# A change to a kernel

A Trainium2 kernel in raw Bass. Each change is traced through the code before it is run; then its result is given, and at the end why.

## The inputs

From the reference program:

~~~python
kernel_name = 'mk_vit_tower_d1_tok_img256_r4_82d0b5'
~~~

The reference program's inputs, by name, type and shape:

~~~text
x: float32 [128, 64, 75, 3]
L0_tok_A: float32 [75, 75]
L0_tok_W0: float32 [3, 128]
L0_tok_b0: float32 [128]
L0_tok_g0: float32 [128]
L0_tok_be0: float32 [128]
L0_tok_m0: float32 [128]
L0_tok_v0: float32 [128]
L0_tok_W1: float32 [128, 128]
L0_tok_b1: float32 [128]
L0_tok_g1: float32 [128]
L0_tok_be1: float32 [128]
L0_tok_m1: float32 [128]
L0_tok_v1: float32 [128]
L0_tok_W2: float32 [128, 64]
L0_tok_b2: float32 [64]
L0_tok_g2: float32 [64]
L0_tok_be2: float32 [64]
L0_tok_m2: float32 [64]
L0_tok_v2: float32 [64]
L0_attn_Wq: float32 [64, 64]
L0_attn_Wk: float32 [64, 64]
L0_attn_Wv: float32 [64, 64]
L0_attn_Wo: float32 [64, 64]
L0_ffn_Wg: float32 [64, 8]
L0_ffn_bg: float32 [8]
L0_ffn_W1: float32 [8, 64, 256]
L0_ffn_b1: float32 [8, 256]
L0_ffn_W2: float32 [8, 256, 64]
L0_ffn_b2: float32 [8, 64]
~~~

## The kernel

This version passes the check below.

~~~python
from contextlib import ExitStack
import numpy as np
import concourse.bass as bass
from concourse import mybir
F32 = mybir.dt.float32
F16 = mybir.dt.float16
U32 = mybir.dt.uint32
ALU = mybir.AluOpType
ACT = mybir.ActivationFunctionType
X = mybir.AxisListType.X
P = 128
EPS = 1e-5
B, T, V, CIN = 128, 64, 75, 3
C = 128
D = 64
E, H = 8, 256
TOKENS = B * T
FRAMES = 5
BLOCK = 125
BLOCKS = FRAMES * V // BLOCK
GROUP = FRAMES * V
GROUPS = 8
HALF = GROUPS // 2 * FRAMES
STEP = 2 * HALF
ITERS = -(-TOKENS // STEP)
PADDED = ITERS * STEP
XCOLS = 2 * CIN * HALF
XLOADS = 10
YROWS = 4 * CIN + 2
SPANS = [[(0, 75, 0, 0), (75, 50, 0, 1)],
         [(0, 25, 50, 0), (25, 75, 0, 1), (100, 25, 0, 2)],
         [(0, 50, 25, 0), (50, 75, 0, 1)]]
FIRST_FRAME = [0, 1, 3]
ABASE = [0, 2 * V, 5 * V]
ACOLS = 7 * V
YTOP, HTOP, ATOP = 2.0 ** 8, 2.0 ** 14, 2.0 ** 14
TINY = 2.0 ** -60
SLACK = 1.001
TILE = 128
QUAD = 4
QTOK = QUAD * TILE
QUADS = TOKENS // QTOK
TILES = TOKENS // TILE
CHUNKS = 2 * E
SPARE = 4
DVE_HIGH = [0, 4, 7, 9, 13]
ACT_HIGH = [e for e in range(CHUNKS) if e not in DVE_HIGH]
XTOP = 2.0 ** 10
def build(nc, dram, out):
    ctx = ExitStack()
    with ctx:
        def sb(name, shape, dt=F32):
            return ctx.enter_context(nc.sbuf_tensor(name, shape, dt))
        def sem(name):
            return ctx.enter_context(nc.semaphore(name))
        bank = [ctx.enter_context(nc.psum_tensor(f"bank{n}", [P, 512], F32)) for n in range(8)]
        xs = sb("xs", [P, PADDED * CIN])
        hbar = sb("hbar", [P, PADDED])
        ident = sb("ident", [P, P])
        ident16 = sb("ident16", [P, P], F16)
        causal = sb("causal", [P, P])
        iota8 = sb("iota8", [P, E])
        at32 = sb("at32", [V, V])
        a32 = sb("a32", [V, V])
        w0t = sb("w0t", [P, CIN])
        bn0 = sb("bn0", [P, 5])
        bn1 = sb("bn1", [P, 5])
        bn1row = sb("bn1row", [P, 5, C])
        bn2row = sb("bn2row", [P, 5, D])
        w1 = sb("w1", [P, C])
        w2 = sb("w2", [P, D])
        wq = sb("wq", [D, D])
        wk = sb("wk", [D, D])
        wv = sb("wv", [D, D])
        wot = sb("wot", [D, D])
        wg = sb("wg", [D + 1, E])
        ew1 = sb("ew1", [P, E * H])
        eb1 = sb("eb1", [P, CHUNKS])
        ew2 = sb("ew2", [P, CHUNKS * D])
        eb2 = sb("eb2", [E * E, E * D])
        stat = sb("stat", [P, 2])
        top = sb("top", [P, 2])
        wstat = sb("wstat", [P, 3])
        wtop = sb("wtop", [P, 3])
        xmax = sb("xmax", [P, XLOADS])
        col = sb("col", [P, 40])
        w4 = sb("w4", [P, 4])
        w4hi = sb("w4hi", [P, 4], F16)
        w4lo = sb("w4lo", [P, 4], F16)
        w0cols = sb("w0cols", [P, YROWS], F16)
        w0x = sb("w0x", [YROWS, C], F16)
        ascaled = sb("ascaled", [V, V])
        ahi = sb("ahi", [V, V], F16)
        alo = sb("alo", [V, V], F16)
        ablkhi = sb("ablkhi", [P, ACOLS], F16)
        ablklo = sb("ablklo", [P, ACOLS], F16)
        vareps = sb("vareps", [P, 2 + C + D])
        root = sb("root", [P, 2 + C + D])
        newton = sb("newton", [P, 2 + C + D])
        g1row = sb("g1row", [P, C])
        w1s = sb("w1s", [P, C])
        g2row = sb("g2row", [P, D])
        w2s = sb("w2s", [P, D])
        ones = sb("ones", [P, P])
        abar = sb("abar", [P, FRAMES, V])
        corr = sb("corr", [P, P])
        bias2 = sb("bias2", [P, D])
        mqk = sb("mqk", [D, D])
        nvo = sb("nvo", [D, D])
        xcur = sb("xcur", [V, XCOLS])
        yhi = sb("yhi", [XCOLS, V], F16)
        ylo = sb("ylo", [XCOLS, V], F16)
        yt = sb("yt", [YROWS, STEP * V], F16)
        h0hi = sb("h0hi", [BLOCK, 2, BLOCKS * C], F16)
        h0lo = sb("h0lo", [BLOCK, 2, BLOCKS * C], F16)
        pt = sb("pt", [P, 2, GROUP])
        q = sb("q", [P, 2, GROUP])
        at = 0
        def again(cols, rows=P):
            nonlocal at
            view = xs[0:rows, at:at + cols]
            at += cols
            return view
        h2all = again(TILES * D)
        xn2t = again(TOKENS // 2).bitcast(F16)
        hb = again(QTOK)
        hs = again(QUAD * D)
        bn = again(QUAD * 6)
        mv = again(QUAD * 2)
        ve = again(QUAD)
        rstd = again(QUAD)
        nt = again(QUAD)
        xn = again(QUAD * D)
        xnt = again(QTOK, D)
        st = again(QTOK, D)
        vo = again(QUAD * D)
        attn = again(QTOK)
        h2 = again(QUAD * D)
        xn2 = again(QUAD * 2 * D)
        xn2q = again(QTOK, D + 1)
        gl = again(QUAD * E)
        mx = again(QUAD * 8)
        mi = again(QUAD * 8).bitcast(U32)
        best = again(TILES * 2)
        which = again(TILES * 2)
        gap = again(TILES)
        egap = again(TILES)
        prob = again(2 * TILES)
        den = again(TILES)
        hit = again(TILES * E)
        wd = again(TILES * E)
        wds = again(TILES * E)
        w1hi = again(E * H // 2).bitcast(F16)
        w1lo = again(E * H // 2).bitcast(F16)
        w2hi = again(CHUNKS * D // 2).bitcast(F16)
        w2lo = again(CHUNKS * D // 2).bitcast(F16)
        wdt = again(2 * TILE, E * E)
        gelu = again(SPARE * QTOK)
        ghi = again(SPARE * QTOK // 2).bitcast(F16)
        glo = again(SPARE * QTOK // 2).bitcast(F16)
        ycomb = again(QUAD * E * D)
        osum = again(QUAD * D)
        ofin = again(QUAD * D)
        assert at <= PADDED * CIN
        s_par = sem("s_par")
        s_late = sem("s_late")
        x_in = [sem(f"x_in{n}") for n in range(XLOADS)]
        s_chain = sem("s_chain")
        s_stat = sem("s_stat")
        s_top = sem("s_top")
        s_asplit = sem("s_asplit")
        s_ablk = sem("s_ablk")
        s_w0c = sem("s_w0c")
        s_w0t = sem("s_w0t")
        s_w0x = sem("s_w0x")
        s_ones = sem("s_ones")
        s_abar = sem("s_abar")
        s_set = sem("s_set")
        s_var = sem("s_var")
        s_root = sem("s_root")
        s_corr = sem("s_corr")
        s_mmset = sem("s_mmset")
        s_ready = sem("s_ready")
        s_alone = sem("s_alone")
        xcur_in = sem("xcur_in")
        y_mm = sem("y_mm")
        y_hi_done = sem("y_hi_done")
        y_split = sem("y_split")
        yt_in = [sem("yt_in_a"), sem("yt_in_b")]
        l0_done = sem("l0_done")
        hi_done = sem("hi_done")
        split_done = sem("split_done")
        a_done = sem("a_done")
        p_copied = sem("p_copied")
        w1_done = sem("w1_done")
        q_done = sem("q_done")
        q_free = sem("q_free")
        hb_in = sem("hb_in")
        b_h = sem("b_h")
        b_dve = sem("b_dve")
        b_var = sem("b_var")
        b_root = sem("b_root")
        b_xn = sem("b_xn")
        b_xt = sem("b_xt")
        b_xtc = sem("b_xtc")
        b_s = sem("b_s")
        b_vo = sem("b_vo")
        b_sc = sem("b_sc")
        b_voc = sem("b_voc")
        b_lg = sem("b_lg")
        b_at = sem("b_at")
        b_cx = sem("b_cx")
        b_h2 = sem("b_h2")
        b_xn2 = sem("b_xn2")
        b_x2t = sem("b_x2t")
        b_x2c = sem("b_x2c")
        b_x2h = sem("b_x2h")
        b_x2l = sem("b_x2l")
        b_gate = sem("b_gate")
        b_top = sem("b_top")
        s_onerow = sem("s_onerow")
        c_gap = sem("c_gap")
        c_exp = sem("c_exp")
        c_dve = sem("c_dve")
        c_wd = sem("c_wd")
        s_wstat = sem("s_wstat")
        s_wtop = sem("s_wtop")
        w_t = sem("w_t")
        w_tc = sem("w_tc")
        b2_done = sem("b2_done")
        b2_used = sem("b2_used")
        z_done = sem("z_done")
        z_act = sem("z_act")
        g_hi = sem("g_hi")
        g_dvehi = sem("g_dvehi")
        g_lo = sem("g_lo")
        y_prod = sem("y_prod")
        y_used = sem("y_used")
        d_dve = sem("d_dve")
        o_done = sem("o_done")
        o_out = [sem("o_out_a"), sem("o_out_b")]
        block = ctx.enter_context(nc.Block())
        def alone(eng, semaphore, value):
            eng.wait_ge(semaphore, value)
            eng.sem_inc(s_alone, 1)
        names = ["g0", "beta0", "wsum", "absb", "yb", "pyb", "sx", "isx", "pra", "sa", "isa", "bound", "pb",
                 "t", "it", "wscale", "rs", "g1", "beta1", "nbeta1", "absum", "ipyb", "ipra", "ipb", "isx2", "tmp",
                 "p1", "s1", "isz", "p2", "s2", "gb", "pg", "sg", "isy"]
        cols = {n: col[:, k:k + 1] for k, n in enumerate(names)}
        SMALL = [(ident, "ident"), (at32, "at"), (a32, "a"), (w0t, "w0t"), (bn0, "bn0"), (bn1, "bn1"), (w1, "w1")]
        LATE = [(causal, "causal"), (iota8, "iota8"), (w2, "w2"), (wq, "wq"), (wk, "wk"), (wv, "wv"), (wot, "wot"),
                (wg, "wg"), (eb1, "eb1"), (ew2, "ew2"), (eb2, "eb2")]
        @block.sync
        def _(sp):
            for t, name in SMALL:
                sp.dma_start(t[:, :], dram[name]).then_inc(s_par, 16)
            sp.dma_start(bn1row[:, :, :], dram["bn1t"].partition_broadcast(P)).then_inc(s_par, 16)
            sp.dma_start(bn2row[:, :, :], dram["bn2t"].partition_broadcast(P)).then_inc(s_par, 16)
            per = PADDED * CIN // XLOADS
            for n in range(XLOADS):
                sp.dma_start(xs[0:V, n * per:(n + 1) * per], dram["x"][:, n * per:(n + 1) * per]).then_inc(x_in[n], 16)
            for t, name in LATE:
                sp.dma_start(t[:, :], dram[name]).then_inc(s_late, 16)
            for k in range(2):
                sp.dma_start(ew1[k * D:k * D + D, :], dram["ew1"]).then_inc(s_late, 16)
            sp.wait_ge(s_asplit, 3)
            for b in range(BLOCKS):
                for row, rows, node, frame in SPANS[b]:
                    c0 = ABASE[b] + frame * V
                    for dst, src in ((ablkhi, ahi), (ablklo, alo)):
                        sp.dma_start(dst[row:row + rows, c0:c0 + V], src[node:node + rows, :]).then_inc(s_ablk, 16)
            def load_y(half):
                for k, part in enumerate((yhi, yhi, ylo, ylo)):
                    sp.dma_start(yt[CIN * k:CIN * k + CIN, half * HALF * V:(half + 1) * HALF * V],
                                 part[half * CIN * HALF:(half + 1) * CIN * HALF, :]).then_inc(yt_in[half], 16)
            sp.wait_ge(y_split, 1)
            load_y(0)
            load_y(1)
            with sp.Fori(0, ITERS - 1) as i:
                sp.wait_ge(y_split, i + 2)
                sp.wait_ge(l0_done, i * GROUPS + GROUPS // 2)
                load_y(0)
                sp.wait_ge(l0_done, i * GROUPS + GROUPS)
                load_y(1)
            with sp.Fori(0, QUADS) as j:
                for h in range(2):
                    sp.wait_ge(o_done, 2 * j + h + 1)
                    src = ofin[:, h * 2 * D:(h + 1) * 2 * D].rearrange("p (t d) -> p t d", t=2)
                    sp.dma_start(out[bass.ds(j * QUAD + 2 * h, 2), :, :].rearrange("t p d -> p t d"), src)\
                      .then_inc(o_out[h], 16)
            sp.wait_ge(o_out[0], 16 + 16 * QUADS)
            sp.wait_ge(o_out[1], 16 + 16 * QUADS)
        @block.gpsimd
        def _(pool):
            pool.wait_ge(s_stat, 1)
            pool.partition_all_reduce(top[:, :], stat[:, :], P, bass.bass_isa.ReduceOp.max).then_inc(s_top, 1)
            pool.tensor_copy(xcur[:, :], xs[0:V, 0:XCOLS]).then_inc(xcur_in, 1)
            with pool.Fori(0, ITERS - 1) as i:
                pool.wait_ge(y_mm, i + 1)
                pool.tensor_copy(xcur[:, :], xs[0:V, bass.ds(i * XCOLS + XCOLS, XCOLS)]).then_inc(xcur_in, 1)
            pool.wait_ge(s_wstat, 1)
            pool.partition_all_reduce(wtop[:, :], wstat[:, :], P, bass.bass_isa.ReduceOp.max).then_inc(s_wtop, 1)
        @block.scalar
        def _(act):
            def y_high(i):
                act.wait_ge(y_mm, i + 1)
                act.activation(yhi[:, :], bank[6][0:XCOLS, 0:V], ACT.Copy, scale=cols["sx"][0:XCOLS, :])\
                   .then_inc(y_hi_done, 1)
            def h0_high(G, s):
                act.wait_ge(l0_done, G + 1)
                act.activation(h0hi[:, s % 2, :], bank[s % 2][0:BLOCK, 0:BLOCKS * C], ACT.Relu).then_inc(hi_done, 1)
            def p_copy(G, s):
                act.wait_ge(a_done, G + 1)
                act.activation(pt[:, s % 2, :], bank[2 + s % 2][:, 0:GROUP], ACT.Copy).then_inc(p_copied, 1)
            act.wait_ge(s_var, 1)
            act.activation(root[:, :], vareps[:, :], ACT.Sqrt).then_inc(s_root, 1)
            act.wait_ge(s_set, 1)
            y_high(0)
            h0_high(0, 0)
            h0_high(1, 1)
            p_copy(0, 0)
            h0_high(2, 2)
            def body(i, last=False):
                for s in range(GROUPS):
                    G = i * GROUPS + s
                    if not (last and s + 1 >= GROUPS):
                        act.wait_ge(w1_done, G + 1)
                        p_copy(G + 1, s + 1)
                    if not (last and s + 3 >= GROUPS):
                        h0_high(G + 3, s + 3)
                    if s == 0 and not last:
                        act.wait_ge(yt_in[0], 64 * (i + 1))
                        act.wait_ge(yt_in[1], 64 * (i + 1))
                        y_high(i + 1)
            with act.Fori(0, ITERS - 1) as i:
                body(i)
            body(ITERS - 1, last=True)
            act.wait_ge(q_free, 2 + ITERS * GROUPS)
            with act.Fori(0, QUADS) as j:
                act.wait_ge(b_h, j + 1)
                act.activation(hb, hbar[:, bass.ds(j * QTOK, QTOK)], ACT.Copy).then_inc(hb_in, 1)
                act.wait_ge(b_var, 2 * j + 1)
                act.activation(rstd, ve, ACT.Sqrt).then_inc(b_root, 1)
                act.wait_ge(b_xt, j + 1)
                act.activation(xnt, bank[1][0:D, :], ACT.Copy).then_inc(b_xtc, 1)
                act.wait_ge(b_s, j + 1)
                act.activation(st, bank[2][0:D, :], ACT.Copy).then_inc(b_sc, 1)
                act.wait_ge(b_var, 2 * j + 2)
                act.activation(rstd, ve, ACT.Sqrt).then_inc(b_root, 1)
                act.wait_ge(b_x2t, j + 1)
                act.wait_ge(b_gate, j + 1)
                act.wait_ge(s_onerow, 1)
                act.activation(xn2q[0:D, :], bank[6][0:D, :], ACT.Copy).then_inc(b_x2c, 1)
                act.activation(xn2t[:, bass.ds(j * QTOK, QTOK)], bank[6][:, :], ACT.Copy, scale=XTOP)\
                   .then_inc(b_x2h, 1)
            act.wait_ge(c_gap, 1)
            act.activation(egap, gap, ACT.Exp).then_inc(c_exp, 1)
            for k in range(TILES // E):
                act.wait_ge(w_t, k + 1)
                if k >= 2:
                    act.wait_ge(b2_done, k - 1)
                act.activation(wdt[:, (k % 2) * TILE:(k % 2 + 1) * TILE], bank[k % 2][0:E * E, 0:TILE], ACT.Copy)\
                   .then_inc(w_tc, 1)
            buf = lambda e: slice(e % SPARE * QTOK, (e % SPARE + 1) * QTOK)
            def gelu_of(n, e):
                act.wait_ge(z_done, n + 1)
                act.wait_ge(g_lo, n + 1)
                act.activation(gelu[:, buf(e)], bank[e % SPARE][:, :], ACT.Gelu, scale=cols["isz"],
                               bias=eb1[:, e:e + 1]).then_inc(z_act, 1)
            def gelu_high(n, e):
                act.wait_ge(z_act, SPARE + n + 1)
                act.wait_ge(y_prod, n + 1)
                act.activation(ghi[:, buf(e)], gelu[:, buf(e)], ACT.Copy, scale=cols["sg"]).then_inc(g_hi, 1)
            with act.Fori(0, QUADS) as j:
                for e in range(CHUNKS):
                    gelu_of(j * CHUNKS + e, e)
                    if e > 0 and e - 1 not in DVE_HIGH:
                        gelu_high(j * CHUNKS + e - 1, e - 1)
                gelu_high(j * CHUNKS + CHUNKS - 1, CHUNKS - 1)
        @block.vector
        def _(v):
            links = [0]
            def link(ins):
                links[0] += 1
                ins.then_inc(s_chain, 1)
                v.wait_ge(s_chain, links[0])
            c = cols
            v.memset(ones[:, :], 1.0).then_inc(s_ones, 1)
            v.memset(ablkhi[:, :], 0.0).then_inc(s_asplit, 1)
            v.memset(ablklo[:, :], 0.0).then_inc(s_asplit, 1)
            v.sem_inc(q_done, 2)
            v.sem_inc(q_free, 2)
            v.sem_inc(y_used, 2)
            v.sem_inc(z_act, SPARE)
            v.sem_inc(g_lo, SPARE)
            v.sem_inc(y_prod, SPARE)
            v.sem_inc(b_x2l, 1)
            v.sem_inc(w1_done, 1)
            v.sem_inc(b_h, 1)
            v.sem_inc(b_gate, 1)
            v.sem_inc(o_out[0], 16)
            v.sem_inc(o_out[1], 16)
            link(v.memset(yt[:, :], 1.0))
            link(v.memset(stat[:, :], 0.0))
            v.wait_ge(s_par, 16 * (len(SMALL) + 2))
            link(v.tensor_copy(ident16[:, :], ident[:, :]))
            link(v.tensor_reduce(stat[0:V, 1:2], a32[:, :], X, ALU.add, apply_absolute_value=True))
            for k, var in ((0, bn0[:, 4:5]), (1, bn1[:, 4:5])):
                link(v.tensor_scalar(vareps[:, k:k + 1], var, EPS, None, ALU.add))
            link(v.tensor_scalar(vareps[:, 2:2 + C], bn1row[:, 4, :], EPS, None, ALU.add))
            v.tensor_scalar(vareps[:, 2 + C:], bn2row[:, 4, :], EPS, None, ALU.add).then_inc(s_var, 1)
            v.wait_ge(s_root, 1)
            link(v.reciprocal(root[:, :], root[:, :]))
            link(v.scalar_tensor_tensor(newton[:, :], root[:, :], -0.5, root[:, :], ALU.mult, ALU.mult))
            link(v.tensor_tensor(newton[:, :], newton[:, :], vareps[:, :], ALU.mult))
            link(v.scalar_tensor_tensor(root[:, :], newton[:, :], 1.5, root[:, :], ALU.add, ALU.mult))
            def batchnorm(b, inverse, gain, beta):
                link(v.tensor_tensor(gain, inverse, b[1], ALU.mult))
                if beta is not None:
                    link(v.tensor_tensor(beta, b[0], b[3], ALU.subtract))
                    link(v.tensor_tensor(beta, beta, gain, ALU.mult))
                    link(v.tensor_tensor(beta, beta, b[2], ALU.add))
            batchnorm([bn0[:, k:k + 1] for k in range(5)], root[:, 0:1], c["g0"], c["beta0"])
            batchnorm([bn1[:, k:k + 1] for k in range(5)], root[:, 1:2], c["g1"], c["beta1"])
            batchnorm([bn1row[:, k, :] for k in range(5)], root[:, 2:2 + C], g1row[:, :], None)
            batchnorm([bn2row[:, k, :] for k in range(5)], root[:, 2 + C:], g2row[:, :], bias2[:, :])
            link(v.tensor_scalar(c["nbeta1"], c["beta1"], -1.0, None, ALU.mult))
            link(v.tensor_scalar(w4[:, 0:CIN], w0t[:, :], c["g0"], None, ALU.mult))
            link(v.tensor_reduce(c["wsum"], w4[:, 0:CIN], X, ALU.add, apply_absolute_value=True))
            link(v.tensor_reduce(c["absb"], c["beta0"], X, ALU.add, apply_absolute_value=True))
            per = PADDED * CIN // XLOADS
            for n in range(XLOADS):
                v.wait_ge(x_in[n], 16)
                link(v.tensor_reduce(xmax[0:V, n:n + 1], xs[0:V, n * per:(n + 1) * per], X, ALU.max,
                                     apply_absolute_value=True))
            v.tensor_reduce(stat[0:V, 0:1], xmax[0:V, :], X, ALU.max).then_inc(s_stat, 1)
            v.wait_ge(s_top, 1)
            def power_of_two(dst, src):
                link(v.tensor_scalar(dst, src, TINY, None, ALU.max))
                link(v.tensor_single_scalar(dst.bitcast(U32), dst.bitcast(U32), 0x7F800000, ALU.bitwise_and))
            power_of_two(c["pra"], top[:, 1:2])
            link(v.reciprocal(c["ipra"], c["pra"]))
            link(v.tensor_scalar(c["sa"], c["ipra"], ATOP, None, ALU.mult))
            link(v.tensor_scalar(ascaled[:, :], at32[:, :], c["sa"][0:V, :], None, ALU.mult))
            link(v.tensor_copy(ahi[:, :], ascaled[:, :]))
            v.tensor_tensor(alo[:, :], ascaled[:, :], ahi[:, :], ALU.subtract).then_inc(s_asplit, 1)
            link(v.tensor_tensor(c["yb"], top[:, 0:1], top[:, 1:2], ALU.mult))
            link(v.tensor_scalar(c["yb"], c["yb"], SLACK, None, ALU.mult))
            power_of_two(c["pyb"], c["yb"])
            link(v.reciprocal(c["ipyb"], c["pyb"]))
            link(v.tensor_scalar(c["sx"], c["ipyb"], YTOP, None, ALU.mult))
            link(v.tensor_scalar(c["isx"], c["pyb"], 1.0 / YTOP, None, ALU.mult))
            link(v.scalar_tensor_tensor(c["bound"], c["wsum"], c["yb"], c["absb"], ALU.mult, ALU.add))
            link(v.tensor_scalar(c["bound"], c["bound"], SLACK, None, ALU.mult))
            power_of_two(c["pb"], c["bound"])
            link(v.reciprocal(c["ipb"], c["pb"]))
            link(v.tensor_scalar(c["t"], c["ipb"], HTOP, None, ALU.mult))
            link(v.tensor_tensor(c["wscale"], c["t"], c["isx"], ALU.mult))
            link(v.tensor_scalar(w4[:, 0:CIN], w4[:, 0:CIN], c["wscale"], None, ALU.mult))
            link(v.tensor_tensor(w4[:, 3:4], c["beta0"], c["t"], ALU.mult))
            link(v.tensor_copy(w4hi[:, :], w4[:, :]))
            link(v.tensor_tensor(w4lo[:, :], w4[:, :], w4hi[:, :], ALU.subtract))
            for k, part in enumerate((w4hi, w4lo, w4hi, w4lo)):
                link(v.tensor_copy(w0cols[:, CIN * k:CIN * k + CIN], part[:, 0:CIN]))
            link(v.tensor_copy(w0cols[:, 12:13], w4hi[:, 3:4]))
            v.tensor_copy(w0cols[:, 13:14], w4lo[:, 3:4]).then_inc(s_w0c, 1)
            link(v.tensor_scalar(c["it"], c["pb"], 1.0 / HTOP, None, ALU.mult))
            link(v.tensor_scalar(c["isa"], c["pra"], 1.0 / ATOP, None, ALU.mult))
            link(v.tensor_tensor(c["rs"], c["it"], c["isa"], ALU.mult))
            link(v.scalar_tensor_tensor(w1s[:, :], w1[:, :], c["rs"], g1row[:, :], ALU.mult, ALU.mult))
            v.wait_ge(s_w0t, 1)
            v.tensor_copy(w0x[:, :], bank[7][0:YROWS, 0:C // 2].bitcast(F16)).then_inc(s_w0x, 1)
            v.wait_ge(s_abar, 1)
            for k in range(FRAMES):
                link(v.tensor_scalar(abar[:, k, :], bank[5][:, 0:V], 1.0 / V, None, ALU.mult))
            v.sem_inc(s_set, 1)
            def y_low(i):
                v.wait_ge(y_hi_done, i + 1)
                v.scalar_tensor_tensor(ylo[:, :], bank[6][0:XCOLS, 0:V], c["sx"][0:XCOLS, :], yhi[:, :],
                                       ALU.mult, ALU.subtract).then_inc(y_split, 1)
            def h0_low(G, s):
                v.wait_ge(hi_done, G + 1)
                v.scalar_tensor_tensor(h0lo[:, s % 2, :], bank[s % 2][0:BLOCK, 0:BLOCKS * C], 0.0, h0hi[:, s % 2, :],
                                       ALU.max, ALU.subtract).then_inc(split_done, 1)
            y_low(0)
            h0_low(0, 0)
            h0_low(1, 1)
            h0_low(2, 2)
            def body(i, last=False):
                for s in range(GROUPS):
                    G = i * GROUPS + s
                    v.wait_ge(w1_done, G + 2)
                    v.wait_ge(q_free, G + 1)
                    v.scalar_tensor_tensor(q[:, s % 2, :], bank[4 + s % 2][:, 0:GROUP], c["nbeta1"],
                                           abar[:, :, :].rearrange("p f u -> p (f u)"), ALU.max, ALU.mult)\
                     .then_inc(q_done, 1)
                    if not (last and s + 3 >= GROUPS):
                        h0_low(G + 3, s + 3)
                    v.wait_ge(q_done, G + 3)
                    v.tensor_reduce(hbar[:, bass.ds(i * STEP + s * FRAMES, FRAMES)],
                                    q[:, s % 2, :].rearrange("p (f u) -> p f u", u=V), X, ALU.add).then_inc(q_free, 1)
                    if s == 0 and not last:
                        y_low(i + 1)
            with v.Fori(0, ITERS - 1) as i:
                body(i)
            body(ITERS - 1, last=True)
            v.wait_ge(s_late, 16 * (len(LATE) + 2))
            link(v.tensor_tensor(w2s[:, :], w2[:, :], g2row[:, :], ALU.mult))
            link(v.tensor_reduce(c["absum"], abar[:, 0, :], X, ALU.add))
            link(v.tensor_tensor(c["tmp"], c["absum"], c["beta1"], ALU.mult))
            v.tensor_scalar(corr[:, :], ones[:, :], c["tmp"], None, ALU.mult).then_inc(s_corr, 1)
            v.wait_ge(s_mmset, 1)
            link(v.tensor_tensor(bias2[:, :], bias2[:, :], bank[7][:, 0:D], ALU.add))
            link(v.tensor_copy(mqk[:, :], bank[7][0:D, D:2 * D]))
            link(v.tensor_copy(nvo[:, :], bank[7][0:D, 2 * D:3 * D]))
            v.sem_inc(s_ready, 1)
            v.memset(xn2q[D:D + 1, :], 1.0).then_inc(s_onerow, 1)
            v.wait_ge(q_free, 2 + ITERS * GROUPS)
            v.wait_ge(s_onerow, 1)
            link(v.tensor_reduce(wstat[:, 0:1], ew1[:, :], X, ALU.max, apply_absolute_value=True))
            link(v.tensor_reduce(wstat[:, 1:2], ew2[:, :], X, ALU.max, apply_absolute_value=True))
            v.tensor_reduce(wstat[:, 2:3], eb1[:, :], X, ALU.max, apply_absolute_value=True).then_inc(s_wstat, 1)
            v.wait_ge(s_wtop, 1)
            for w, hi, lo, k, p, scale in ((ew1, w1hi, w1lo, 0, "p1", "s1"), (ew2, w2hi, w2lo, 1, "p2", "s2")):
                power_of_two(c[p], wtop[:, k:k + 1])
                link(v.reciprocal(c[scale], c[p]))
                link(v.tensor_scalar(c[scale], c[scale], HTOP, None, ALU.mult))
                link(v.tensor_scalar(w[:, :], w[:, :], c[scale], None, ALU.mult))
                link(v.tensor_copy(hi, w[:, :]))
                link(v.tensor_tensor(lo, w[:, :], hi, ALU.subtract))
            link(v.tensor_scalar(c["isz"], c["p1"], 1.0 / (HTOP * XTOP), None, ALU.mult))
            link(v.scalar_tensor_tensor(c["gb"], wtop[:, 0:1], float(D) * 1.01, wtop[:, 2:3], ALU.mult, ALU.add))
            power_of_two(c["pg"], c["gb"])
            link(v.reciprocal(c["sg"], c["pg"]))
            link(v.tensor_scalar(c["sg"], c["sg"], HTOP, None, ALU.mult))
            link(v.tensor_scalar(c["isy"], c["pg"], 1.0 / HTOP, None, ALU.mult))
            link(v.scalar_tensor_tensor(c["isy"], c["isy"], 1.0 / HTOP, c["p2"], ALU.mult, ALU.mult))
            def norm(j, which_norm, base, k, dst, src, copies=1):
                for t in range(QUAD):
                    v.bn_stats(bn[:, 6 * t:6 * t + 6], src[:, t * D:(t + 1) * D]).then_inc(b_dve, 1)
                alone(v, b_dve, base + k + QUAD)
                for t in range(QUAD):
                    v.bn_aggr(mv[:, 2 * t:2 * t + 2], bn[:, 6 * t:6 * t + 6]).then_inc(b_dve, 1)
                v.wait_ge(b_dve, base + k + 2 * QUAD)
                v.tensor_scalar(ve, mv.rearrange("p (t s) -> p t s", s=2)[:, :, 1], EPS, None, ALU.add).then_inc(b_var, 1)
                v.wait_ge(b_root, 2 * j + which_norm + 1)
                v.reciprocal(rstd, rstd).then_inc(b_dve, 1)
                k += 2 * QUAD + 1
                v.wait_ge(b_dve, base + k)
                v.scalar_tensor_tensor(nt, rstd, -0.5, rstd, ALU.mult, ALU.mult).then_inc(b_dve, 1)
                k += 1
                v.wait_ge(b_dve, base + k)
                v.tensor_tensor(nt, nt, ve, ALU.mult).then_inc(b_dve, 1)
                k += 1
                v.wait_ge(b_dve, base + k)
                v.scalar_tensor_tensor(rstd, nt, 1.5, rstd, ALU.add, ALU.mult).then_inc(b_dve, 1)
                k += 1
                v.wait_ge(b_dve, base + k)
                for t in range(QUAD):
                    to, by = dst[:, t * copies * D:(t + 1) * copies * D], src[:, t * D:(t + 1) * D]
                    if copies > 1:
                        to = to.rearrange("p (k d) -> p k d", k=copies)
                        by = by.unsqueeze(1).broadcast_to([P, copies, D])
                    last = v.tensor_scalar(to, by, mv[:, 2 * t:2 * t + 1], rstd[:, t:t + 1], ALU.subtract, ALU.mult)
                    if t < QUAD - 1:
                        last.then_inc(b_dve, 1)
                return last, k + QUAD - 1
            STEPS = 1 + 2 * (3 * QUAD + 3) + 1 + 1 + 2 * QUAD
            with v.Fori(0, QUADS) as j:
                base = j * STEPS
                v.wait_ge(b_h, j + 2)
                v.tensor_tensor(hs.rearrange("p (t d) -> p t d", t=QUAD),
                                bank[0][:, 0:QUAD * D].rearrange("p (t d) -> p t d", t=QUAD),
                                bias2[:, :].unsqueeze(1).broadcast_to([P, QUAD, D]), ALU.add).then_inc(b_dve, 1)
                v.wait_ge(b_dve, base + 1)
                last, k = norm(j, 0, base, 1, xn, hs)
                last.then_inc(b_xn, 1)
                v.wait_ge(b_vo, j + 1)
                v.tensor_copy(vo, bank[3][:, 0:QUAD * D]).then_inc(b_voc, 1)
                v.wait_ge(b_lg, j + 1)
                v.scalar_tensor_tensor(attn.rearrange("p (t l) -> p t l", t=QUAD),
                                       bank[4][:, :].rearrange("p (t l) -> p t l", t=QUAD), 0.0,
                                       causal[:, :].unsqueeze(1).broadcast_to([P, QUAD, TILE]), ALU.max, ALU.mult)\
                 .then_inc(b_at, 1)
                v.wait_ge(b_cx, j + 1)
                v.tensor_tensor(h2, hs, bank[5][:, 0:QUAD * D], ALU.add).then_inc(b_dve, 1)
                k += 1
                v.wait_ge(b_dve, base + k)
                v.tensor_copy(h2all[:, bass.ds(j * QUAD * D, QUAD * D)], h2).then_inc(b_h2, 1)
                last, k = norm(j, 1, base, k, xn2, h2, copies=2)
                last.then_inc(b_xn2, 1)
                v.wait_ge(b_x2h, j + 1)
                low = xn2t[D:2 * D, bass.ds(j * QTOK, QTOK)]
                v.scalar_tensor_tensor(low, bank[6][D:2 * D, :], XTOP, low, ALU.mult, ALU.subtract).then_inc(b_x2l, 1)
                v.wait_ge(b_gate, j + 2)
                v.tensor_copy(gl, bank[7][:, 0:QUAD * E]).then_inc(b_dve, 1)
                k += 1
                alone(v, b_dve, base + k)
                for t in range(QUAD):
                    v.max(mx[:, 8 * t:8 * t + 8], gl[:, E * t:E * t + E]).then_inc(b_dve, 1)
                    k += 1
                alone(v, b_dve, base + k)
                for t in range(QUAD):
                    v.max_index(mi[:, 8 * t:8 * t + 8], mx[:, 8 * t:8 * t + 8], gl[:, E * t:E * t + E]).then_inc(b_dve, 1)
                    k += 1
                v.wait_ge(b_dve, base + k)
                first = lambda a: a.rearrange("p (t k) -> p t k", k=8)[:, :, 0:2]
                v.tensor_copy(best[:, bass.ds(j * QUAD * 2, QUAD * 2)].rearrange("p (t k) -> p t k", k=2), first(mx))\
                 .then_inc(b_top, 1)
                v.tensor_copy(which[:, bass.ds(j * QUAD * 2, QUAD * 2)].rearrange("p (t k) -> p t k", k=2), first(mi))\
                 .then_inc(b_top, 1)
                v.wait_ge(b_top, 2 * j + 2)
                v.wait_ge(b_h2, j + 1)
                assert k == STEPS
            n = [0]
            def step(ins):
                n[0] += 1
                ins.then_inc(c_dve, 1)
                v.wait_ge(c_dve, n[0])
            pair = best.rearrange("p (t k) -> p t k", k=2)
            v.tensor_tensor(gap, pair[:, :, 1], pair[:, :, 0], ALU.subtract).then_inc(c_gap, 1)
            v.wait_ge(c_exp, 1)
            step(v.tensor_scalar(den, egap, 1.0, None, ALU.add))
            step(v.reciprocal(prob[:, 0:TILES], den))
            step(v.tensor_tensor(prob[:, TILES:2 * TILES], prob[:, 0:TILES], egap, ALU.mult))
            wd3 = wd.rearrange("p (t e) -> p t e", e=E)
            hit3 = hit.rearrange("p (t e) -> p t e", e=E)
            expert = iota8[:, :].unsqueeze(1).broadcast_to([P, TILES, E])
            chosen = which.rearrange("p (t k) -> p t k", k=2)
            for k, dst in enumerate((wd3, hit3)):
                step(v.tensor_tensor(dst, expert, chosen[:, :, k:k + 1].broadcast_to([P, TILES, E]), ALU.is_equal))
                step(v.tensor_tensor(dst, dst, prob[:, k * TILES:(k + 1) * TILES].unsqueeze(2)
                                     .broadcast_to([P, TILES, E]), ALU.mult))
            step(v.tensor_tensor(wd, wd, hit, ALU.add))
            v.sem_inc(c_wd, 1)
            for k in range(TILES // E):
                v.wait_ge(b2_done, k + 1)
                part = h2all[:, k * E * D:(k + 1) * E * D]
                v.tensor_tensor(part, part, bank[2 + k % 2][:, :], ALU.add).then_inc(b2_used, 1)
            step(v.tensor_scalar(wds, wd, c["isy"], None, ALU.mult))
            v.wait_ge(b2_used, TILES // E)
            buf = lambda e: slice(e % SPARE * QTOK, (e % SPARE + 1) * QTOK)
            def gelu_low(j, e):
                n = j * CHUNKS + e
                v.wait_ge(y_prod, n + 1)
                if e in DVE_HIGH:
                    k = j * len(DVE_HIGH) + DVE_HIGH.index(e) + 1
                    v.wait_ge(z_act, SPARE + n + 1)
                    v.tensor_scalar(ghi[:, buf(e)], gelu[:, buf(e)], c["sg"], None, ALU.mult).then_inc(g_dvehi, 1)
                    v.wait_ge(g_dvehi, k)
                else:
                    v.wait_ge(g_hi, j * len(ACT_HIGH) + ACT_HIGH.index(e) + 1)
                v.scalar_tensor_tensor(glo[:, buf(e)], gelu[:, buf(e)], c["sg"], ghi[:, buf(e)],
                                       ALU.mult, ALU.subtract).then_inc(g_lo, 1)
            WEIGHS = 12
            def weigh(j, half, pair, k):
                if pair == 0:
                    v.wait_ge(y_prod, SPARE + j * CHUNKS + (half + 1) * CHUNKS // 2)
                for t in range(2):
                    tile_no = 2 * pair + t
                    dst = ycomb[:, tile_no * E * D + half * E // 2 * D:tile_no * E * D + (half + 1) * E // 2 * D]
                    src = bank[4 + 2 * half + pair][:, t * E // 2 * D:(t + 1) * E // 2 * D]
                    w = wds[:, bass.ds((j * QUAD + tile_no) * E + half * E // 2, E // 2)]
                    v.tensor_tensor(dst.rearrange("p (e d) -> p e d", e=E // 2),
                                    src.rearrange("p (e d) -> p e d", e=E // 2),
                                    w.unsqueeze(2).broadcast_to([P, E // 2, D]), ALU.mult).then_inc(d_dve, 1)
                v.wait_ge(d_dve, j * WEIGHS + 2 * k + 2)
                if pair == 1:
                    v.sem_inc(y_used, 1)
            def add_up(j, pair):
                for t in range(2):
                    tile_no = 2 * pair + t
                    yc = ycomb[:, tile_no * E * D:(tile_no + 1) * E * D]
                    v.tensor_reduce(osum[:, tile_no * D:(tile_no + 1) * D], yc.rearrange("p (e d) -> p d e", e=E),
                                    X, ALU.add).then_inc(d_dve, 1)
                v.wait_ge(d_dve, j * WEIGHS + 8 + 2 * pair + 2)
                v.wait_ge(o_out[pair], 16 * j + 16)
                v.tensor_tensor(ofin[:, pair * 2 * D:(pair + 1) * 2 * D], osum[:, pair * 2 * D:(pair + 1) * 2 * D],
                                h2all[:, bass.ds((j * QUAD + 2 * pair) * D, 2 * D)], ALU.add).then_inc(o_done, 1)
            def body(j, behind):
                for e in range(CHUNKS):
                    gelu_low(j, e)
                    if behind and e in (2, 3):
                        weigh(j - 1, 1, e - 2, e)
                    if behind and e in (5, 7):
                        add_up(j - 1, (e - 5) // 2)
                    if e in (10, 11):
                        weigh(j, 0, e - 10, e - 10)
            body(0, behind=False)
            with v.Fori(1, QUADS) as j:
                body(j, behind=True)
            weigh(QUADS - 1, 1, 0, 2)
            weigh(QUADS - 1, 1, 1, 3)
            add_up(QUADS - 1, 0)
            add_up(QUADS - 1, 1)
        @block.tensor
        def _(pe):
            def y_product(i):
                pe.wait_ge(xcur_in, i + 1)
                pe.matmul(bank[6][0:XCOLS, 0:V], xcur[:, :], at32[:, :], start=True, stop=True).then_inc(y_mm, 1)
            def l0(s):
                g = s % GROUPS
                for b in range(BLOCKS):
                    n = (g * BLOCKS + b) * BLOCK
                    mm = pe.matmul(bank[s % 2][0:BLOCK, b * C:(b + 1) * C], yt[:, n:n + BLOCK], w0x[:, :],
                                   start=True, stop=True, skip_group_check=True)
                mm.then_inc(l0_done, 1)
            def a_product(s):
                first = True
                for b in range(BLOCKS):
                    width = len(SPANS[b]) * V
                    c0 = FIRST_FRAME[b] * V
                    for h, a in ((h0hi, ablkhi), (h0hi, ablklo), (h0lo, ablkhi)):
                        mm = pe.matmul(bank[2 + s % 2][:, c0:c0 + width], h[:, s % 2, b * C:(b + 1) * C],
                                       a[0:BLOCK, ABASE[b]:ABASE[b] + width], start=first,
                                       stop=(b == BLOCKS - 1 and h is h0lo), skip_group_check=True)
                        first = False
                mm.then_inc(a_done, 1)
            def w1_product(s):
                pe.matmul(bank[4 + s % 2][:, 0:GROUP], w1s[:, :], pt[:, s % 2, :], start=True, stop=True)\
                  .then_inc(w1_done, 1)
            pe.wait_ge(s_ones, 1)
            pe.wait_ge(s_par, 16 * (len(SMALL) + 2))
            pe.matmul(bank[5][:, 0:V], ones[0:V, :], a32[:, :], start=True, stop=True).then_inc(s_abar, 1)
            pe.wait_ge(s_w0c, 1)
            pe.transpose(bank[7][0:YROWS, 0:C // 2].bitcast(F16), w0cols[:, :], ident16[:, :]).then_inc(s_w0t, 1)
            pe.wait_ge(s_w0x, 1)
            y_product(0)
            pe.wait_ge(s_ablk, 16 * 2 * sum(len(x) for x in SPANS))
            pe.wait_ge(s_set, 1)
            pe.wait_ge(yt_in[0], 64)
            l0(0)
            l0(1)
            pe.wait_ge(split_done, 1)
            a_product(0)
            l0(2)
            def body(i, last=False):
                for s in range(GROUPS):
                    G = i * GROUPS + s
                    if not (last and s + 1 >= GROUPS):
                        pe.wait_ge(split_done, G + 2)
                        a_product(s + 1)
                    if s == 1:
                        pe.wait_ge(yt_in[1], 64 * (i + 1))
                    if s == 5 and not last:
                        pe.wait_ge(yt_in[0], 64 * (i + 2))
                    if not (last and s + 3 >= GROUPS):
                        l0(s + 3)
                    if s == 0 and not last:
                        y_product(i + 1)
                    pe.wait_ge(p_copied, G + 1)
                    pe.wait_ge(q_done, G + 1)
                    w1_product(s)
            with pe.Fori(0, ITERS - 1) as i:
                body(i)
            body(ITERS - 1, last=True)
            pe.wait_ge(s_corr, 1)
            pe.matmul(bank[7][:, 0:D], corr[:, :], w2s[:, :], start=True, stop=True, skip_group_check=True)
            pe.matmul(bank[7][0:D, D:2 * D], wq[:, :], wk[:, :], start=True, stop=True, skip_group_check=True)
            pe.matmul(bank[7][0:D, 2 * D:3 * D], wv[:, :], wot[:, :], start=True, stop=True, skip_group_check=True)\
              .then_inc(s_mmset, 1)
            pe.wait_ge(s_ready, 1)
            tok = lambda t: slice(t * TILE, (t + 1) * TILE)
            ch = lambda t: slice(t * D, (t + 1) * D)
            with pe.Fori(0, QUADS) as j:
                pe.wait_ge(hb_in, j + 1)
                for t in range(QUAD):
                    mm = pe.matmul(bank[0][:, ch(t)], hb[:, tok(t)], w2s[:, :], start=True, stop=True)
                mm.then_inc(b_h, 1)
                alone(pe, b_xn, j + 1)
                for t in range(QUAD):
                    mm = pe.transpose(bank[1][0:D, tok(t)], xn[:, ch(t)], ident[:, :])
                mm.then_inc(b_xt, 1)
                alone(pe, b_xtc, j + 1)
                pe.matmul(bank[2][0:D, :], mqk[:, :], xnt, start=True, stop=True).then_inc(b_s, 1)
                for t in range(QUAD):
                    mm = pe.matmul(bank[3][:, ch(t)], xnt[:, tok(t)], nvo[:, :], start=True, stop=True)
                mm.then_inc(b_vo, 1)
                pe.wait_ge(b_sc, j + 1)
                for t in range(QUAD):
                    mm = pe.matmul(bank[4][:, tok(t)], xnt[:, tok(t)], st[:, tok(t)], start=True, stop=True)
                mm.then_inc(b_lg, 1)
                pe.wait_ge(b_voc, j + 1)
                pe.wait_ge(b_at, j + 1)
                for t in range(QUAD):
                    mm = pe.matmul(bank[5][:, ch(t)], attn[:, tok(t)], vo[:, ch(t)], start=True, stop=True)
                mm.then_inc(b_cx, 1)
                alone(pe, b_xn2, j + 1)
                pe.wait_ge(b_x2l, j + 1)
                for t in range(QUAD):
                    mm = pe.transpose(bank[6][:, tok(t)], xn2[:, 2 * t * D:2 * (t + 1) * D], ident[:, :])
                mm.then_inc(b_x2t, 1)
                pe.wait_ge(b_x2c, j + 1)
                for t in range(QUAD):
                    mm = pe.matmul(bank[7][:, t * E:(t + 1) * E], xn2q[:, tok(t)], wg[:, :], start=True, stop=True)
                mm.then_inc(b_gate, 1)
            pe.wait_ge(c_wd, 1)
            def transpose_weights(k):
                if k >= 2:
                    pe.wait_ge(w_tc, k - 1)
                pe.transpose(bank[k % 2][0:E * E, 0:TILE], wd[:, k * E * E:(k + 1) * E * E], ident[:, :])\
                  .then_inc(w_t, 1)
            transpose_weights(0)
            for k in range(TILES // E):
                if k + 1 < TILES // E:
                    transpose_weights(k + 1)
                pe.wait_ge(w_tc, k + 1)
                if k >= 2:
                    pe.wait_ge(b2_used, k - 1)
                pe.matmul(bank[2 + k % 2][:, :], wdt[:, (k % 2) * TILE:(k % 2 + 1) * TILE], eb2[:, :],
                          start=True, stop=True).then_inc(b2_done, 1)
            pe.wait_ge(b2_used, TILES // E)
            pe.wait_ge(b_x2l, 1 + QUADS)
            pe.wait_ge(b_top, 2 * QUADS)
            def z_product(j, e):
                pe.wait_ge(z_act, j * CHUNKS + e + 1)
                for w in (w1hi, w1lo):
                    mm = pe.matmul(bank[e % SPARE][:, :], w[:, e * P:(e + 1) * P], xn2t[:, bass.ds(j * QTOK, QTOK)],
                                   start=(w is w1hi), stop=(w is w1lo))
                mm.then_inc(z_done, 1)
            def y_product(j, e):
                pe.wait_ge(g_lo, SPARE + j * CHUNKS + e + 1)
                half, expert = e // E, e // 2 % (E // 2)
                if e % E == 0:
                    pe.wait_ge(y_used, 2 * j + half + 1)
                for t in range(QUAD):
                    at = (t % 2) * E // 2 * D + expert * D
                    b0 = e % SPARE * QTOK + t * TILE
                    for g, w in ((ghi, w2hi), (ghi, w2lo), (glo, w2hi)):
                        mm = pe.matmul(bank[4 + 2 * half + t // 2][:, at:at + D], g[:, b0:b0 + TILE],
                                       w[:, e * D:(e + 1) * D],
                                       start=(e % E == 0 and t % 2 == 0 and g is ghi and w is w2hi),
                                       stop=(e % E == E - 1 and t % 2 == 1 and g is glo), skip_group_check=True)
                mm.then_inc(y_prod, 1)
            AHEAD = 3
            for e in range(AHEAD):
                z_product(0, e)
            def body(j, last=False):
                for e in range(CHUNKS):
                    if e + AHEAD < CHUNKS:
                        z_product(j, e + AHEAD)
                    elif not last:
                        z_product(j + 1, e + AHEAD - CHUNKS)
                    y_product(j, e)
            with pe.Fori(0, QUADS - 1) as j:
                body(j)
            body(QUADS - 1, last=True)
def kernel(**inputs):
    import numpy as _np
    import concourse.bacc as _bacc
    from concourse.bass_utils import run_bass_kernel_spmd as _run
    g = {k: _np.ascontiguousarray(v) for k, v in inputs.items()}
    x = _np.zeros((PADDED, V, CIN), _np.float32)
    x[:TOKENS] = g["x"].reshape(TOKENS, V, CIN)
    bn = [_np.stack([g[f"L0_tok_{n}{i}"] for n in ("b", "g", "be", "m", "v")]) for i in range(3)]
    eb2 = _np.zeros((E, E, E, D), _np.float32)
    for k in range(E):
        eb2[k, :, k] = g["L0_ffn_b2"]
    token = _np.arange(TILE)
    allowed = (token[:, None] <= token[None, :]) & (token[:, None] // T == token[None, :] // T)
    arrays = {
        "x": x.reshape(2 * ITERS, HALF, V, CIN).transpose(2, 0, 3, 1).reshape(V, PADDED * CIN),
        "a": g["L0_tok_A"], "at": g["L0_tok_A"].T,
        "w0t": g["L0_tok_W0"].T, "w1": g["L0_tok_W1"], "w2": g["L0_tok_W2"],
        "bn0": bn[0].T, "bn1": bn[1].T, "bn1t": bn[1], "bn2t": bn[2],
        "wq": g["L0_attn_Wq"], "wk": g["L0_attn_Wk"], "wv": g["L0_attn_Wv"], "wot": g["L0_attn_Wo"].T,
        "wg": _np.concatenate([g["L0_ffn_Wg"], g["L0_ffn_bg"][None]]),
        "ew1": g["L0_ffn_W1"].transpose(1, 0, 2).reshape(D, E * H),
        "eb1": g["L0_ffn_b1"].reshape(CHUNKS, P).T,
        "ew2": g["L0_ffn_W2"].reshape(CHUNKS, P, D).transpose(1, 0, 2).reshape(P, CHUNKS * D),
        "eb2": eb2.reshape(E * E, E * D),
        "ident": _np.eye(P, dtype=_np.float32),
        "causal": (allowed / _np.maximum(token % T, 1)[None, :]).astype(_np.float32),
        "iota8": _np.tile(_np.arange(E, dtype=_np.float32), (P, 1)),
    }
    arrays = {f"in_{k}": _np.ascontiguousarray(v) for k, v in arrays.items()}
    nc = _bacc.Bacc("TRN2", target_bir_lowering=False, num_devices=1)
    dram = {k[3:]: nc.dram_tensor(k, v.shape, F32, kind="ExternalInput").ap() for k, v in arrays.items()}
    out = nc.dram_tensor("out_0", (TILES, TILE, D), F32, kind="ExternalOutput").ap()
    build(nc, dram, out)
    r = _run(nc, [arrays], core_ids=[0])
    return r.results[0]["out_0"].reshape(B, T, D)
~~~

## The check

Each version is built for the chip and then run in the instruction-level simulator with its race detector on. The run must end, and the outputs must be finite and agree with the reference within bounds. A version can fail by a data race, a semaphore race, a deadlock, NaN or inf, wrong values, a read of memory that it has not written, or a refusal by the build. The simulator fills memory that was never written with NaN and refuses most reads of bytes that still belong to an earlier tile.

## Change 1, to the kernel above

~~~diff
--- before.py
+++ after.py
@@ -43,8 +43,10 @@
 TILES = TOKENS // TILE
 CHUNKS = 2 * E
 SPARE = 4
-DVE_HIGH = [0, 4, 7, 9, 13]
+DVE_HIGH = [0, 7, 13]
 ACT_HIGH = [e for e in range(CHUNKS) if e not in DVE_HIGH]
+POOL_LOW = [2, 5, 10, 12]
+DVE_LOW = [e for e in range(CHUNKS) if e not in POOL_LOW]
 XTOP = 2.0 ** 10
 def build(nc, dram, out):
     ctx = ExitStack()
@@ -234,6 +236,7 @@
         g_hi = sem("g_hi")
         g_dvehi = sem("g_dvehi")
         g_lo = sem("g_lo")
+        g_poollo = sem("g_poollo")
         y_prod = sem("y_prod")
         y_used = sem("y_used")
         d_dve = sem("d_dve")
@@ -243,6 +246,9 @@
         def alone(eng, semaphore, value):
             eng.wait_ge(semaphore, value)
             eng.sem_inc(s_alone, 1)
+        def wait_low(eng, j, e):
+            done, mine = (g_poollo, POOL_LOW) if e in POOL_LOW else (g_lo, DVE_LOW)
+            eng.wait_ge(done, (j + 1) * len(mine) + mine.index(e) + 1)
         names = ["g0", "beta0", "wsum", "absb", "yb", "pyb", "sx", "isx", "pra", "sa", "isa", "bound", "pb",
                  "t", "it", "wscale", "rs", "g1", "beta1", "nbeta1", "absum", "ipyb", "ipra", "ipb", "isx2", "tmp",
                  "p1", "s1", "isz", "p2", "s2", "gb", "pg", "sg", "isy"]
@@ -300,6 +306,13 @@
                 pool.tensor_copy(xcur[:, :], xs[0:V, bass.ds(i * XCOLS + XCOLS, XCOLS)]).then_inc(xcur_in, 1)
             pool.wait_ge(s_wstat, 1)
             pool.partition_all_reduce(wtop[:, :], wstat[:, :], P, bass.bass_isa.ReduceOp.max).then_inc(s_wtop, 1)
+            with pool.Fori(0, QUADS) as j:
+                for e in POOL_LOW:
+                    b = slice(e % SPARE * QTOK, (e % SPARE + 1) * QTOK)
+                    pool.wait_ge(y_prod, j * CHUNKS + e + 1)
+                    pool.wait_ge(g_hi, j * len(ACT_HIGH) + ACT_HIGH.index(e) + 1)
+                    pool.scalar_tensor_tensor(glo[:, b], gelu[:, b], cols["sg"], ghi[:, b],
+                                              ALU.mult, ALU.subtract).then_inc(g_poollo, 1)
         @block.scalar
         def _(act):
             def y_high(i):
@@ -361,10 +374,11 @@
                     act.wait_ge(b2_done, k - 1)
                 act.activation(wdt[:, (k % 2) * TILE:(k % 2 + 1) * TILE], bank[k % 2][0:E * E, 0:TILE], ACT.Copy)\
                    .then_inc(w_tc, 1)
+            act.activation(egap, gap, ACT.Gelu)
             buf = lambda e: slice(e % SPARE * QTOK, (e % SPARE + 1) * QTOK)
-            def gelu_of(n, e):
-                act.wait_ge(z_done, n + 1)
-                act.wait_ge(g_lo, n + 1)
+            def gelu_of(j, e):
+                act.wait_ge(z_done, j * CHUNKS + e + 1)
+                wait_low(act, j - (e < SPARE), (e - SPARE) % CHUNKS)
                 act.activation(gelu[:, buf(e)], bank[e % SPARE][:, :], ACT.Gelu, scale=cols["isz"],
                                bias=eb1[:, e:e + 1]).then_inc(z_act, 1)
             def gelu_high(n, e):
@@ -373,7 +387,7 @@
                 act.activation(ghi[:, buf(e)], gelu[:, buf(e)], ACT.Copy, scale=cols["sg"]).then_inc(g_hi, 1)
             with act.Fori(0, QUADS) as j:
                 for e in range(CHUNKS):
-                    gelu_of(j * CHUNKS + e, e)
+                    gelu_of(j, e)
                     if e > 0 and e - 1 not in DVE_HIGH:
                         gelu_high(j * CHUNKS + e - 1, e - 1)
                 gelu_high(j * CHUNKS + CHUNKS - 1, CHUNKS - 1)
@@ -392,7 +406,8 @@
             v.sem_inc(q_free, 2)
             v.sem_inc(y_used, 2)
             v.sem_inc(z_act, SPARE)
-            v.sem_inc(g_lo, SPARE)
+            v.sem_inc(g_lo, len(DVE_LOW))
+            v.sem_inc(g_poollo, len(POOL_LOW))
             v.sem_inc(y_prod, SPARE)
             v.sem_inc(b_x2l, 1)
             v.sem_inc(w1_done, 1)
@@ -679,7 +694,8 @@
                                 h2all[:, bass.ds((j * QUAD + 2 * pair) * D, 2 * D)], ALU.add).then_inc(o_done, 1)
             def body(j, behind):
                 for e in range(CHUNKS):
-                    gelu_low(j, e)
+                    if e in DVE_LOW:
+                        gelu_low(j, e)
                     if behind and e in (2, 3):
                         weigh(j - 1, 1, e - 2, e)
                     if behind and e in (5, 7):
@@ -819,7 +835,7 @@
                                    start=(w is w1hi), stop=(w is w1lo))
                 mm.then_inc(z_done, 1)
             def y_product(j, e):
-                pe.wait_ge(g_lo, SPARE + j * CHUNKS + e + 1)
+                wait_low(pe, j, e)
                 half, expert = e // E, e // 2 % (E // 2)
                 if e % E == 0:
                     pe.wait_ge(y_used, 2 * j + half + 1)
~~~

### Trace

1. The diff, in order.
   - `DVE_HIGH` shrinks to [0, 7, 13]; `POOL_LOW` = [2, 5, 10, 12] and `DVE_LOW` are new.
   - New semaphore `g_poollo`, and helper `wait_low`.
   - A Pool loop writes `glo` from `gelu`, `ghi` and `sg`.
   - Activation gains an unsignalled `activation(egap, gap, ACT.Gelu)`.
   - `gelu_of` takes `(j, e)` and uses `wait_low`.
   - Vector presets `g_lo` to 12 and `g_poollo` to 4.
   - Vector runs `gelu_low` only for `DVE_LOW`.
   - TensorE's `y_product` uses `wait_low`.

2. The lists. `DVE_LOW` = [0,1,3,4,6,7,8,9,11,13,14,15], 12 entries. `ACT_HIGH` = [1,2,3,4,5,6,8,9,10,11,12,14,15], 13 entries. Together 12+4 covers all lows and 3+13 all highs. Is any Pool chunk's high part made on Vector? 2, 5, 10 and 12 are all in `ACT_HIGH`, so `ACT_HIGH.index(e)` exists. All of 0, 7, 13 are in `DVE_LOW`, so the `tensor_scalar` that makes the high part still runs inside `gelu_low`.

3. Counts in `wait_low(pe, j, e)`.
   - j=0, e=0: `g_lo` >= 12+0+1 = 13, the preset plus the first Vector low.
   - j=0, e=2: `g_poollo` >= 4+0+1 = 5, the first Pool low.
   - j=7, e=10: `g_poollo` >= 32+2+1 = 35; preset 4, seven trips of 4 and three more give 35.
   - j=15, e=15: `g_lo` >= 192+12 = 204; preset 12, 180 from fifteen trips and 12 more give 204.
   
   Each wait names exactly its own chunk.

4. Counts in `gelu_of`, which must wait for the low part four chunks back.
   - j=0, e=0: arguments (-1, 12), giving `g_poollo` >= 0+3+1 = 4, met by the preset.
   - j=0, e=1: (-1, 13), `g_lo` >= 0+9+1 = 10, met by 12.
   - e=3: (-1, 15), 12, met.
   - e=4: (0, 0), `g_lo` >= 13.
   - j=1, e=0: (0, 12), `g_poollo` >= 4+3+1 = 8, the fourth Pool low of trip 0.
   - j=15, e=15: (15, 11), `g_lo` >= 192+8+1 = 201, where 11 has index 8.
   
   The intermediate j-1 is -1 on the first trip, but the compared value is never negative. The boolean subtracted is a Python 0 or 1.

5. The `gelu` slot. Can ACT overwrite it while a high or low part reads? A Pool low follows `g_hi` for its own chunk; Vector's follows `g_hi` or `g_dvehi`. So the low's completion also covers the high read, and step 4's wait covers both. Distance four equals `SPARE`.

6. The Pool inputs. For j=0, e=2: `g_hi` >= 0+1+1 = 2, that is, highs 1 and 2. `gelu_high` waits `z_act` for its own chunk before reading, and increments `g_hi` on the producing instruction, so both `gelu` and `ghi` have landed. For j=3, e=12: 39+10+1 = 50, where 12 has index 10; three trips of 13 plus eleven give 50. The last is j=15, e=12: 195+11 = 206, also exact. `sg` is written by linked Vector instructions before `c_wd`; TensorE waits `c_wd`, then makes z, then ACT makes the gelu. The chain reaches Pool through `g_hi`.

7. Pool's write of `glo`. Slot e%4 was last read by the product four chunks back. Pool waits `y_prod` >= 16j+e+1 with 4 preset, so products through 16j+e-4 are complete. At j=0, e=2 the value 3 is met by the preset and no product has used the slot. At e=5 the value 6 needs two products, 0 and 1; product 1 used slot 1. A Vector low in the same slot, such as 1 before 5, is ordered because product 1 waited on it. Conversely, Vector's low 6 in slot 2 waits for product 2, which waited on Pool's low 2. Each product reads `ghi` as well, and its low wait carries the high.

8. `glo` aliases `xs`. Could Pool write over x data still in use? x loads were waited on by Vector, Pool's own copies to `xcur` fed `y_mm`, and the whole first phase lies before the `g_hi` increments. The Trainium skill's GPSIMD page warns that consecutive Pool instructions are no barrier between cores when one reads partitions another core wrote. Here each instruction is elementwise on the same partitions, and its inputs `gelu` and `ghi` come from ACT with a semaphore wait. `wtop` goes to Vector through `s_wtop`. That warning does not bite.

9. The extra Gelu. Does it overwrite `egap` before Vector has read it? Vector reads `egap` in `den` and in the second `prob` step, each waited through `c_dve`, before `sem_inc(c_wd, 1)`. TensorE waits `c_wd` before any transpose of the weights, and ACT has waited `w_t` up to 8 before the new line. Its write is therefore after those reads and after the Exp. `gap` was ordered by `c_gap`. Nothing reads `egap` later, so the missing increment leaves no consumer unguarded.

10. Presets. Can `g_poollo` increments from Vector and Pool mix unordered? Vector adds 4 before its setup; Pool's first add follows `s_wstat` and `g_hi`, both downstream of Vector's later work. The threshold 4 belongs to the preset and 5 onward to Pool in order. `g_lo` has Vector alone.

11. Deadlock. ACT's gelu(n) needs low(n-4), which needs high(n-4), issued right after gelu(n-3), or for chunk 15 before it, when ACT owns it. Pool's low(n) needs high(n) and product n-4. Product n needs low(n). All point backward. Vector at e=10 enters `weigh(j, 0, 0)`, waiting 4+16j+8, products through 7; these need lows through 7, with 2 and 5 on Pool, which does not wait on that weigh. Product 8 needs `y_used` 2j+2, from the weigh after e=3, which needs only the previous trip's product 15. Trip j+1's e=0 waits on Pool's low 12, whose high follows gelu 13. No cycle.

12. Legality and arithmetic. Pool's operands are SBUF only, as its lack of PSUM access demands: fp32 `gelu`, fp16 `ghi`, a [P,1] fp32 scalar and fp16 output, 512 columns. The formula is unchanged, `gelu*sg - ghi`. The Trainium skill does not say whether this two-operator form is accepted on that engine; no line shows a refusal. Shared ports with Vector cost time only. Highs 4 and 9 moving to ACT use the same scale and Copy form as their neighbours. No SBUF is added.

13. Weighing. Every threshold names its own chunk, and the reuse of all three four-slot buffers stays ordered. The riskiest new access is Pool's write of `glo`, closed by `pool.wait_ge(y_prod, j * CHUNKS + e + 1)` together with the `g_hi` wait. What remains is the builder's acceptance of the Pool instruction. The forecast is that the version should pass.

Verdict before the run: it passes the check (chance of passing: 83 in 100).

### Result

The version was refused by the build.

~~~text
ValueError: I-206: Engine Pool is invalid for TensorScalarPtr instruction. Must be DVE. A scalar_tensor_tensor runs only on the Vector engine (DVE), and the compiler refuses the program. Use nc.vector.scalar_tensor_tensor
  line 896, in kernel: build(nc, dram, out)
  line 299, in build: @block.gpsimd
  line 314, in _: pool.scalar_tensor_tensor(glo[:, b], gelu[:, b], cols["sg"], ghi[:, b],
~~~

## Trying a fix

The message refuses a `scalar_tensor_tensor` on Pool and says it runs only on the Vector engine. Its line 314 is the call in the new Pool loop; lines 299 and 896 only enclose it. Change 1 added that call; every other such call is on Vector. Step 12 left this acceptance open. The repair must keep the four low parts on Pool with permitted instructions. Two `tensor_tensor` calls do: multiply `gelu` in place by broadcast `sg`, then subtract `ghi`. Nobody needs the unscaled slot after `g_hi`, and ACT refills it only after `g_poollo`. The second call reads the first's result, so a semaphore, `g_poolmul`, is needed between them. A `tensor_scalar` with `sg` is avoided, because the message names TensorScalarPtr as invalid on Pool.

~~~diff
--- before.py
+++ after.py
@@ -238,4 +238,5 @@
         g_lo = sem("g_lo")
         g_poollo = sem("g_poollo")
+        g_poolmul = sem("g_poolmul")
         y_prod = sem("y_prod")
         y_used = sem("y_used")
@@ -312,6 +313,8 @@
                     pool.wait_ge(y_prod, j * CHUNKS + e + 1)
                     pool.wait_ge(g_hi, j * len(ACT_HIGH) + ACT_HIGH.index(e) + 1)
-                    pool.scalar_tensor_tensor(glo[:, b], gelu[:, b], cols["sg"], ghi[:, b],
-                                              ALU.mult, ALU.subtract).then_inc(g_poollo, 1)
+                    pool.tensor_tensor(gelu[:, b], gelu[:, b], cols["sg"].broadcast_to([P, QTOK]), ALU.mult)\
+                        .then_inc(g_poolmul, 1)
+                    pool.wait_ge(g_poolmul, j * len(POOL_LOW) + POOL_LOW.index(e) + 1)
+                    pool.tensor_tensor(glo[:, b], gelu[:, b], ghi[:, b], ALU.subtract).then_inc(g_poollo, 1)
         @block.scalar
         def _(act):
~~~

Both Pool calls are plain two-tensor operations in SBUF. `sg` is a power of two, so the stored product is exact and the difference is unchanged. `g_poolmul` counts 1 to 64, four per trip, with Pool its only user. The in-place write follows the high part's read and precedes `g_poollo`. Risks are the builder's view of the broadcast or of the mixed fp32 and fp16 operands, and a race that the early refusal hid. A pass is likelier. Chance of passing: 82 in 100.

The patched version passed the check.

The run confirms that the builder takes both `tensor_tensor` calls and that the counts and order hold in the simulator; the patched version was not run on a chip. The patch cures the fault and keeps the four low parts on Pool. It gives up the single fused instruction for two with a wait between them. Whether `g_poolmul` is needed, and whether `tensor_scalar` with `sg` would be refused, no run tested alone.

## Why change 1 failed

The deciding rule is the builder's, and it comes from the message: a `scalar_tensor_tensor` runs only on the Vector engine. This refusal turned on the pairing of engine and instruction form; it named no shape, dtype or semaphore count. Before the change these lines were safe because every low part was issued through `v.scalar_tensor_tensor` inside `gelu_low`.

The trace in hindsight. Step 12 is the weak one. It wrote "no line shows a refusal" and let the forecast rest on acceptance. PSUM access, dtypes and the column count were checked, but the form's legality on Pool was left open, and the forecast of a pass in step 13, which proved false, took it for granted.

The printed code gave a warning: every `scalar_tensor_tensor` of the passing kernel is issued through `v`, while its Pool block issues only `partition_all_reduce` and `tensor_copy` besides its waits. That does not prove the rule, but it made this the first use of the form on that engine. Step 13 named the write of `glo` as the riskiest access and mentioned the builder's acceptance only as what remained, so the ranking was inverted.

The counts in steps 3, 4 and 6 hold on a recount. The failing version never ran, so its first result tested none of them. The patched version keeps the lists, the presets, `wait_low` and the extra Gelu, and it passed, so the split itself works in the simulator.

To carry over. When a change moves an instruction to another engine, check first that this exact instruction form is allowed there, before recounting its semaphores. Here `scalar_tensor_tensor` was moved from Vector to Pool, and the build accepts it only on Vector.
